# A change to a kernel

A Trainium2 kernel in raw Bass. Each change is traced through the code before it is run; then its result is given, and at the end why.

## The inputs

The reference program's inputs, by name, type and shape:

~~~text
x: float32 [16, 256, 512]
ctx_1024: float32 [16, 256, 512]
g_xattn: float32 [1]
g_ffn: float32 [1]
L0_xattn_Wq: float32 [512, 512]
L0_xattn_Wkv: float32 [512, 1024]
L0_ffn_gate_w: float32 [512, 8]
L0_ffn_gate_b: float32 [8]
L0_ffn_w1: float32 [8, 512, 512]
L0_ffn_b1: float32 [8, 512]
L0_ffn_w2: float32 [8, 512, 512]
L0_ffn_b2: float32 [8, 512]
L0_ffn_w3: float32 [8, 512, 512]
L0_ffn_b3: float32 [8, 512]
~~~

## The kernel

This version passes the check below. Parts that the changes do not touch are left out, as marked.

~~~python
from contextlib import ExitStack
import numpy as np
import concourse.bass as bass
from concourse import mybir
F32 = mybir.dt.float32
F32R = mybir.dt.float32r
I32 = mybir.dt.int32
U32 = mybir.dt.uint32
BF16 = mybir.dt.bfloat16
ALU = mybir.AluOpType
ACT = mybir.ActivationFunctionType
AX_X = mybir.AxisListType.X
P = 128
B, S, D, E = 16, 256, 512, 8
TOK = B * S
TOPK = 2
DC = D // P
RC = S // P
TILE = 352
# ... lines 20 to 24 left out
NT = (TOK * TOPK + E * (TILE - 1)) // TILE
REGION = TILES_MAX * TILE
NSLOT = E * REGION
GLO = 32
EPS = 1e-5
SCALE = 1.0 / float(np.sqrt(D))
def need(eng, sem, value):
    if not isinstance(value, int) or value > 0:
        eng.wait_ge(sem, value)
# ... lines 34 to 47 left out
QB = 32
# ... lines 49 to 52 left out
KNOWN = B - 4
EARLY = 8
# ... lines 55 to 67 left out
    for left in range(AHEAD, 0, -1):
# ... lines 69 to 71 left out
def flamingo_block(nc, x, x_t, ctx_t, g_xattn, g_ffn, wq_t, wk_t, wv, gate_w, gate_b,
# ... lines 73 to 77 left out
    rows_dram = nc.dram_tensor("rows_dram", (TILE, D), F32).ap()
# ... lines 79 to 81 left out
    with ExitStack() as ctx:
        def sem(name):
            return ctx.enter_context(nc.semaphore(name))
        def alloc(stack, name, shape, dt):
            return stack.enter_context(nc.sbuf_tensor(name, shape, dt))
# ... lines 87 to 92 left out
        tg_ffn = alloc(ctx, "tg_ffn", [P, 1], F32)
# ... lines 94 to 108 left out
        tile_onehot = alloc(ctx, "tile_onehot", [P, E, NT], F32)
        part = alloc(ctx, "part", [P, DC], F32)
        v_add = alloc(ctx, "v_add", [P, E, DC], F32)
        v_sum = alloc(ctx, "v_sum", [P, E, DC], F32)
# ... lines 113 to 190 left out
        with ExitStack() as ph:
# ... lines 192 to 198 left out
            wb = alloc(ph, "wb", [P, TILE, 2], F32)
# ... lines 200 to 207 left out
            bias = [alloc(ph, f"bias{n}", [P, DC], F32) for n in range(3)]
            idx = alloc(ph, "idx", [P, TH, 2], U32)
            nb3 = alloc(ph, "nb3", [P, DC], F32)
            wsum = alloc(ph, "wsum", [P, 1], F32)
            acc = alloc(ph, "acc", [P, DC], F32)
            h_hi1 = alloc(ph, "h_hi1", [P, DC, TILE], F32R)
            h_lo1 = alloc(ph, "h_lo1", [P, DC, TILE], F32R)
            bias_last = alloc(ph, "bias_last", [P, DC], F32)
            nb3_last = alloc(ph, "nb3_last", [P, DC], F32)
            wsum_last = alloc(ph, "wsum_last", [P, 1], F32)
            acc_last = alloc(ph, "acc_last", [P, DC], F32)
            part_last = alloc(ph, "part_last", [P, DC], F32)
# ... lines 220 to 222 left out
            h_hi, h_lo = [h_hi0, h_hi1], [h_lo0, h_lo1]
            w_hi, w_lo = [w_hi0, w_hi1, w_hi2], [w_lo0, w_lo1, w_lo2]
        with ExitStack() as ph:
            vs_rest = alloc(ph, "vs_rest", [P, DC, E], F32)
            v3 = alloc(ph, "v3", [P, DC, 3, E], BF16)
            v_rows = alloc(ph, "v_rows", [P, 2, D], F32)
            v24 = alloc(ph, "v24", [3 * E, D], BF16)
        bank = [ctx.enter_context(nc.psum_tensor(f"bank{n}", [P, 512], F32)) for n in range(8)]
# ... lines 231 to 236 left out
        def layer_banks(n, m):
            first = {(0, 0): (0, 1, 2, 6), (0, 1): (4, 5, 6, 0), (1, 0): (0, 1, 2, 3),
                     (2, 0): (4, 5, 6, 0), (1, 1): (1, 2, 3, 7)}
            own = (0, 1, 2, 3) if n == 1 else (4, 5, 6, 7)
            return [bank[b] for b in (first.get((n, m), own) if isinstance(m, int) else own)]
        def row_banks(m):
            first = {0: (1, 2, 0), 1: (4, 5, 3), 2: (1, 2, 3)}
            return [bank[b] for b in (first.get(m, (0, 1, 2)) if isinstance(m, int) else (0, 1, 2))]
        first_qa = [bank[0], bank[1], bank[2], bank[7]]
        def gate_banks(m):
            return [bank[4], bank[5]] if isinstance(m, int) and m == B - 1 else bG
# ... lines 248 to 250 left out
        R_PROB = bR[:, 256:256 + RC * E]
# ... lines 252 to 284 left out
        v_acc = sem("v_acc")
# ... lines 286 to 289 left out
        w_los = [sem(f"w_los{n}") for n in range(3)]
# ... lines 291 to 294 left out
        l_done = [sem(f"l_done{n}") for n in range(3)]
        relu_done = [sem(f"relu_done{n}") for n in range(2)]
        h_his = [sem(f"h_his{n}") for n in range(2)]
        h_los = [sem(f"h_los{n}") for n in range(2)]
        bn_step, gate_step = sem("bn_step"), sem("gate_step")
        gate_low_done = sem("gate_low_done")
# ... lines 301 to 306 stand in the diff
        NTOP, NSTEP = 6, 9
        NEARLY, NTAB = 11, 17
        waited = {name: sem(f"waited_{name}") for name in ("sp", "act", "pool", "dve", "pe")}
        def buf(m, parity):
            return m - KNOWN + 1 if isinstance(m, int) and m > KNOWN else parity
        def sends_by_end(n):
# ... lines 313 to 326 stand in the diff
            return n - pool_rows(n)
        def wait_alone(eng, name):
            eng.sem_inc(waited[name], 1)
        def tiles_in_use(eng):
            eng.wait_ge(table_step, NTAB)
# ... lines 332 to 338 left out
        def _(sp):
# ... lines 340 to 345 left out
            sp.dma_start(g_raw[:, 0:1], g_xattn.rearrange("(a n) -> a n", a=1).broadcast_to([P, 1])).then_inc(s_small, 16)
            sp.dma_start(g_raw[:, 1:2], g_ffn.rearrange("(a n) -> a n", a=1).broadcast_to([P, 1])).then_inc(s_small, 16)
# ... lines 348 to 355 left out
            def store_xn2(m):
                need(sp, xn2_ready, RC * (m + 1))
                sp.dma_start(xn2_v[bass.ds(m, 1)].rearrange("a p c d -> p a c d"),
                             xn2[:].rearrange("p (a c) d -> p a c d", a=1)).then_inc(xn2_out, 16)
            def load_gate_rows(m):
                need(sp, xn2_out, 16 * (m + 1))
                need(sp, gt_ready, m)
                for q in range(NQ):
                    rows = xn2_dram[bass.ds(m * S, S), q * P:(q + 1) * P].rearrange("(g b) d -> b g d", b=QB)
                    sp.dma_start(gate_rows[q * QB:(q + 1) * QB], rows).then_inc(gate_rows_in, 16)
            def batch(b, parity):
                if exists(b + 1, B) and not (isinstance(b, int) and b + 1 == 0):
                    need(sp, c_los, b + 1)
                    sp.dma_start(c_raw[:], ctx_t[b + 1] if isinstance(b, int) else
                                 ctx_t[bass.ds(b + 1, 1)].rearrange("a p c s -> (a p) c s")).then_inc(c_in, 16)
                if exists(b + 3, B):
# ... lines 372 to 375 left out
                    sp.dma_start(x_all[:, bass.ds(b + 3, 1)], x_v[bass.ds(b + 3, 1)].rearrange("a p c d -> p a c d")
# ... lines 377 to 379 left out
                if exists(b + 2, B) and not (isinstance(b, int) and b + 2 == 0):
                    need(sp, xt_los, b + 2)
                    sp.dma_start(xt_raw[:], x_t[b + 2] if isinstance(b, int) else
                                 x_t[bass.ds(b + 2, 1)].rearrange("a p c s -> (a p) c s")).then_inc(xt_in, 16)
# ... lines 384 to 387 left out
            def load_w(n, m):
# ... lines 389 to 391 left out
                def load():
# ... lines 393 to 395 left out
                    else:
                        for q in range(NQ):
                            rows = w_dram[0][bass.ds(e, 1), :, q].rearrange("a (i k) d -> i (a k) d", k=DC)
                            sp.dma_start(w_raw[0][q * QB:(q + 1) * QB], rows).then_inc(w_in[0], 16)
# ... lines 400 to 470 left out
            def load_quarters(m):
# ... lines 472 to 475 left out
                for q in range(NQ):
                    rows = rows_dram[:, q * P:(q + 1) * P].rearrange("(g b) d -> b g d", b=QB)
# ... lines 478 to 501 left out
            tiles = tiles_in_use(sp)
# ... lines 503 to 512 left out
        def _(pool):
# ... lines 514 to 529 left out
            def inverse_deviation(mv, rn, done, m):
                wait_alone(pool, "pool")
                pool.tensor_scalar(rn[:, 0, :], mv[:, :, 1], EPS, None, ALU.add).then_inc(done, 1)
                pool.wait_ge(done, 4 * m + 1)
                pool.tensor_tensor(rn[:, 1, :], rn[:, 0, :], mhalf[:], ALU.pow).then_inc(done, 1)
                pool.wait_ge(done, 4 * m + 2)
                wait_alone(pool, "pool")
            def norm1_scale(m):
# ... lines 538 to 540 left out
                pool.tensor_scalar(rn1[:, 2, :], rn1[:, 1, :], SCALE, None, ALU.mult).then_inc(ln1_small, 1)
                pool.tensor_scalar(rn1[:, 3, :], rn1[:, 1, :], -SCALE, None, ALU.mult).then_inc(ln1_small, 1)
            def norm2_scale(m):
# ... lines 544 to 546 left out
                pool.tensor_scalar(rn2[:, 2, :], mv2[:, :, 0], -1.0, None, ALU.mult).then_inc(ln2_small, 1)
                pool.wait_ge(ln2_small, 4 * m + 3)
                pool.tensor_tensor(rn2[:, 3, :], rn2[:, 2, :], rn2[:, 1, :], ALU.mult).then_inc(ln2_small, 1)
            def context_low(m):
                need(pool, c_his, m + 1)
                pool.tensor_tensor(c_lo[:], c_raw[:], c_hi[:].bitcast(F32), ALU.subtract).then_inc(c_los, 1)
# ... lines 553 to 574 left out
            def gather(m):
# ... lines 576 to 583 left out
                rows = xn2_dram[0:KNOWN * S] if isinstance(m, int) and m < EARLY else xn2_dram
                for c, (_, n) in enumerate(CHUNKS):
                    pool.indirect_dma_start(xg[0:n, c], None, rows,
                                            bass.IndirectOffsetOnAxis(ap=idx[0:n, c, 0:1], axis=0)
                                            ).then_inc(gathered, 16)
            def h_low(n, m):
# ... lines 590 to 592 left out
                for k in range(2):
                    pool.wait_ge(h_his[n], 2 * m + k + 1)
                    pool.tensor_tensor(h_lo[n][:, 2 * k:2 * k + 2], h[:, 2 * k:2 * k + 2],
                                       h_hi[n][:, 2 * k:2 * k + 2].bitcast(F32), ALU.subtract).then_inc(h_los[n], 1)
            for n in range(DC):
                pool.wait_ge(s_wk_hi, n + 1)
                pool.tensor_tensor(wk_lo[:, n], wk_raw[:, n], wk_hi[:, n].bitcast(F32), ALU.subtract
# ... lines 600 to 610 left out
            h_low(1, 1)
            h_low(0, 2)
            gather(4)
            def tile(j, left):
                if has_tile(3, left):
                    gather(j + 3)
# ... lines 617 to 627 stand in the diff
                need(act, nbias_ready, 2 * (m + 1))
                need(act, tp_done, m)
                for c in range(RC):
                    act.activation(pexp[:, c], bS[:, c * S:(c + 1) * S], ACT.Exp, bias=nbias[:, c:c + 1],
                                   scale=rn1[:, 2, c:c + 1], accum_out=ssum[:, c:c + 1]).then_inc(exp_done, 1)
            def xt_high(m):
                act.wait_ge(xt_in, 16 * (m + 1))
                need(act, qa_done, 2 * m)
                act.activation(by_row(xt_hi), by_token(xt_raw), ACT.Copy).then_inc(xt_his, 1)
            def v_high(m):
                need(act, pv_done, 2 * m)
                for k in range(RC):
                    need(act, v_done, 2 * m + k + 1)
                    act.activation(v_hi[:, k], bV[k][:], ACT.Copy).then_inc(v_his, 1)
            def context_high(m):
                need(act, c_in, 16 * (m + 1))
                need(act, v_done, 2 * m)
                act.activation(c_hi[:], c_raw[:], ACT.Copy).then_inc(c_his, 1)
            def pt_high(m):
                need(act, tp_done, m + 1)
                act.activation(pt_hi[:], bS[:].rearrange("p (c s) -> p c s", c=RC), ACT.Copy).then_inc(pt_his, 1)
            def gt_high_late(m):
                need(act, gate_done, m)
                act.wait_ge(gt_ready, m + 1)
                act.activation(gt_hi[:], gt_raw[:], ACT.Copy).then_inc(gt_his, 2)
            def gt_high(m):
                need(act, gate_done, m)
                for k in range(2):
                    need(act, tg_done, 2 * (m - GATE_BLOCKS) + k + 1)
                    act.activation(gt_hi[:, 2 * k:2 * k + 2], gate_banks(m)[k][:].rearrange("p (c s) -> p c s", c=2),
                                   ACT.Copy).then_inc(gt_his, 1)
            def qa_high(m):
                need(act, sc_done, m)
                if isinstance(m, int) and m == 0:
                    for n in range(DC):
                        act.wait_ge(qa_done, n // 2 + 1)
                        copied = act.activation(qa_hi[:, n], first_qa[n][:, 0:S], ACT.Copy)
# ... lines 665 to 667 left out
                for k in range(2):
                    need(act, qa_done, 2 * m + k + 1)
                    act.activation(qa_hi[:, 2 * k:2 * k + 2], bQ[k][:].rearrange("p (c s) -> p c s", c=2),
                                   ACT.Copy).then_inc(qa_his, 1)
            def gate_low(m):
                act.wait_ge(gate_done, m + 1)
                act.activation(logit_low[:], R_LOGIT_LOW, ACT.Identity, bias=gb[:, 0:1]).then_inc(gate_low_done, 1)
            def gate_exp(m):
                need(act, gmax_ready, m + 1)
                act.activation(R_LOGIT, logit[:], ACT.Exp, bias=gmax[:, 0:1], accum_out=gsum[:, 0:1]
# ... lines 678 to 735 left out
            def split_last_w(m):
                act.wait_ge(w_in[2], W_IN[2] * (m + 1))
                act.wait_ge(l_done[0], 2 * (m + 1))
                act.activation(w_hi[0][:], w_raw[2][:], ACT.Copy).then_inc(w_his[2], 1)
            def last_relu(m):
                act.wait_ge(b_in[1], 16 * (m + 1))
                act.wait_ge(l_done[0], 2 * (m + 1))
                for k in range(2):
                    act.wait_ge(l_done[1], 2 * m + k + 1)
                    act.wait_ge(h_los[0], 2 * m + k + 1)
                    for oc in range(2 * k, 2 * k + 2):
                        act.activation(h[:, oc], layer_banks(1, m)[oc][:, 0:TILE], ACT.Relu,
                                       bias=bias[1][:, oc:oc + 1]).then_inc(relu_done[1], 1)
                    act.wait_ge(relu_done[1], DC * m + 2 * k + 2)
                    act.activation(et_hi[:, 2 * k:2 * k + 2], h[:, 2 * k:2 * k + 2], ACT.Copy).then_inc(h_his[1], 1)
            def split_w(n, m):
                act.wait_ge(w_in[n], W_IN[n] * (m + 1))
                need(act, l_done[n], 2 * m)
                act.activation(w_hi[n][:], w_raw[n][:], ACT.Copy).then_inc(w_his[n], 1)
# ... lines 755 to 758 left out
            def relu_half(n, m, k):
                act.wait_ge(l_done[n], 2 * m + k + 1)
# ... lines 761 to 764 left out
                for oc in range(2 * k, 2 * k + 2):
                    act.activation(h[:, oc], layer_banks(n, m)[oc][:, 0:TILE], ACT.Relu,
                                   bias=bias[n][:, oc:oc + 1]).then_inc(relu_done[n], 1)
# ... lines 768 to 770 left out
                act.wait_ge(relu_done[n], DC * m + 2 * k + 2)
                act.activation(h_hi[n][:, 2 * k:2 * k + 2], h[:, 2 * k:2 * k + 2], ACT.Copy).then_inc(h_his[n], 1)
# ... lines 773 to 776 left out
            def et_high(m, chunks=range(TH)):
                need(act, l_done[0], 2 * m)
                if not isinstance(m, int):
                    act.wait_ge(et_ready, m - BY_BLOCKS + 1)
                    act.activation(et_hi[:], et[:], ACT.Copy).then_inc(et_his, TH)
                    return
                for c in chunks:
                    a, n = CHUNKS[c]
                    act.wait_ge(te_done, TH * m + c + 1)
                    act.activation(et_hi[:, :, a:a + n], row_banks(m)[c][:, 0:DC * n].rearrange("p (c s) -> p c s", c=DC),
                                   ACT.Copy).then_inc(et_his, 1)
# ... lines 788 to 814 left out
            def tile(j, left):
                if left == 1:
                    split_last_w(j)
                    last_relu(j)
                elif has_tile(0, left):
                    split_w(2, j)
                    relu(1, j)
                if has_tile(1, left):
                    split_w(1, j + 1)
                    relu(0, j + 1)
                if has_tile(2, left):
                    split_w(0, j + 2)
                    et_high(j + 2)
            tile(1, AHEAD + 1)
            tile_pipeline(act, tile, tiles_in_use(act))
            def v_half(k):
# ... lines 831 to 845 stand in the diff
            dve.wait_ge(s_pool_const, 5)
            dve.tensor_copy(ident_half[:], ident[:]).then_inc(s_half, 1)
            dve.tensor_copy(tri_half[:], tri[:]).then_inc(s_half, 1)
            dve.tensor_copy(iota_e[:], iota_i[:]).then_inc(s_conv, 1)
            dve.tensor_copy(ebase[:], ebase_i[:]).then_inc(s_conv, 1)
            dve.tensor_copy(jidx[:], jidx_i[:]).then_inc(s_conv, 1)
            dve.tensor_copy(base[:, 0], ebase_i[:]).then_inc(s_conv, 1)
            dve.tensor_scalar(thr[:], jidx_i[:, 0:TILES_MAX], float(TILE), None, ALU.mult).then_inc(s_conv, 1)
            dve.memset(gw[:].bitcast(F32), 0.0).then_inc(s_gw_zero, 1)
            dve.memset(v_sum[:], 0.0).then_inc(v_step, 1)
            dve.wait_ge(v_step, 1)
            dve.wait_ge(s_conv, 5)
            for n, less in enumerate((TILE, 1)):
                dve.scalar_tensor_tensor(out=thr_e[:, n], in0=thr[:].unsqueeze(1).broadcast_to([P, E, TILES_MAX]),
                                         scalar=float(less), in1=ebase[:].unsqueeze(2).broadcast_to([P, E, TILES_MAX]),
                                         op0=ALU.add, op1=ALU.add).then_inc(s_conv, 1)
            dve.tensor_scalar(first_row[:], jidx[:], float(TILE), None, ALU.mult).then_inc(s_conv, 1)
            dve.wait_ge(s_conv, 8)
            def stats(src_batch, st, mv, done, step_sem_base):
                wait_alone(dve, "dve")
                for c in range(RC):
                    dve.bn_stats(st[:, c], x_all[:, bass.ds(src_batch, 1), c].rearrange("p a d -> p (a d)")
# ... lines 868 to 870 left out
                for c in range(RC):
                    dve.bn_aggr(mv[:, c], st[:, c]).then_inc(done, 1)
            def low(dst, src, hi, done):
                dve.tensor_tensor(dst, src, hi.bitcast(F32), ALU.subtract).then_inc(done, 1)
            def two(bk):
                return bk[:].rearrange("p (c s) -> p c s", c=2)
            def exp_bias(m):
# ... lines 878 to 882 left out
                dve.tensor_tensor(nbias[:], smax[:], rn1[:, 3, :], ALU.mult).then_inc(nbias_ready, 1)
# ... lines 884 to 902 left out
            def gt_low_late(m):
                dve.wait_ge(gt_his, 2 * (m + 1))
                dve.tensor_tensor(gt_lo[:], gt_raw[:], gt_hi[:].bitcast(F32), ALU.subtract).then_inc(gt_los, 2)
# ... lines 906 to 909 left out
            def slots(m, parity):
                k = buf(m, parity)
                dve.wait_ge(rank_done, m + 1)
                dve.tensor_copy(ind24[:, bass.ds(m * S, S)], R_IND).then_inc(slot_step, 1)
                dve.tensor_tensor(base[:, 1], base[:, 0], R_TOT[:, 0:E], ALU.add).then_inc(slot_step, 1)
                dve.wait_ge(slot_step, NSTEP * m + 2)
                dve.tensor_tensor(full[:].rearrange("p c e -> p (c e)"), R_RANK,
                                  base[:].rearrange("p c e -> p (c e)"), ALU.add).then_inc(slot_step, 1)
                dve.wait_ge(slot_step, NSTEP * m + 3)
                dve.tensor_tensor(base[:, 0], base[:, 1], R_TOT[:, E:2 * E], ALU.add).then_inc(slot_step, 1)
# ... lines 920 to 922 left out
                dve.tensor_reduce(pos[:], prod[:], AX_X, ALU.add).then_inc(slot_step, 1)
# ... lines 924 to 1046 left out
            def write_table(do, first, n):
                rows = slice(first, first + n)
# ... lines 1049 to 1079 left out
            def wq_minus_mean(n):
                dve.wait_ge(s_wq_in[n], 16)
                dve.tensor_reduce(wq_mean[:, n, 0:1], wq_raw[:, n], AX_X, ALU.add).then_inc(s_wq_sum, 1)
                dve.wait_ge(s_wq_sum, n + 1)
                dve.tensor_scalar(wq_mean[:, n, 1:2], wq_mean[:, n, 0:1], -1.0 / D, None, ALU.mult).then_inc(s_wq_mean, 1)
# ... lines 1085 to 1100 left out
            def w_low(n, m):
                dve.wait_ge(w_his[n], m + 1)
                low(w_lo[n][:], w_raw[n][:], w_hi[n][:], w_los[n])
            def first_w_low(n, k):
                dve.wait_ge(w_first_hi if (n, k) == (0, 0) else w_his[n], 1)
                low(w_lo[n][:, 2 * k:2 * k + 2], w_raw[n][:, 2 * k:2 * k + 2], w_hi[n][:, 2 * k:2 * k + 2],
                    w_first_lo if k == 0 else w_los[n])
            def last_w_low(m):
                dve.wait_ge(w_his[2], m + 1)
                dve.wait_ge(l_done[0], 2 * (m + 1))
                low(w_lo[0][:], w_raw[2][:], w_hi[0][:], w_los[2])
            def last_h_rest(m):
                for k in range(2):
                    dve.wait_ge(h_his[1], 2 * m + k + 1)
                    low(et_lo[:, 2 * k:2 * k + 2], h[:, 2 * k:2 * k + 2], et_hi[:, 2 * k:2 * k + 2], h_los[1])
# ... lines 1116 to 1120 left out
            def et_low(m, chunks=range(TH)):
                if not isinstance(m, int):
                    dve.wait_ge(et_his, TH * (m + 1))
                    dve.tensor_tensor(et_lo[:], et[:], et_hi[:].bitcast(F32), ALU.subtract).then_inc(et_los, TH)
# ... lines 1125 to 1130 left out
            def h_rest(n, m, halves=range(2)):
                for k in halves:
                    dve.wait_ge(h_his[n], 2 * m + k + 1)
                    low(h_lo[n][:, 2 * k:2 * k + 2], h[:, 2 * k:2 * k + 2], h_hi[n][:, 2 * k:2 * k + 2], h_los[n])
            def weights_of(m):
                dve.wait_ge(b_in[2], 16 * (m + 1))
                dve.wait_ge(wb_in, 16 * (m + 1))
                dve.tensor_scalar(nb3[:], bias[2][:], -1.0, None, ALU.mult).then_inc(wsum_step, 1)
                dve.tensor_reduce(wsum[:], wb[:, :, 1], AX_X, ALU.add).then_inc(wsum_step, 1)
            def weights_of_last(m):
                dve.wait_ge(last_bias_in, 16)
                dve.wait_ge(last_wb_in, 16)
                dve.tensor_scalar(nb3_last[:], bias_last[:], -1.0, None, ALU.mult).then_inc(wsum_step, 1)
                dve.tensor_reduce(wsum_last[:], wb_last[:, :, 1], AX_X, ALU.add).then_inc(wsum_step, 1)
                dve.wait_ge(wsum_step, 2 * m + 2)
            def weighted(z, oc, nb, w, total):
                dve.scalar_tensor_tensor(out=z, in0=z, scalar=nb[:, oc:oc + 1], in1=w[:, :, 1], op0=ALU.max, op1=ALU.mult,
                                         accum_out=total[:, oc:oc + 1]).then_inc(tail_small, 1)
            def add_to_v(m, out, b, ws, total, cols, begun):
                need(dve, v_acc, 2 * begun)
                dve.scalar_tensor_tensor(out=out[:, cols], in0=b[:, cols], scalar=ws[:, 0:1], in1=total[:, cols],
                                         op0=ALU.mult, op1=ALU.add).then_inc(part_done, 1)
                dve.wait_ge(part_done, begun + 1)
                n = cols.stop - cols.start
                dve.tensor_tensor(v_add[:, :, cols], out[:, cols].unsqueeze(1).broadcast_to([P, E, n]),
                                  tile_onehot[:, :, bass.ds(m, 1)].broadcast_to([P, E, n]), ALU.mult
# ... lines 1157 to 1171 stand in the diff
            slots(B - 3, (B - 3) % 2)
            v_low(B - 1)
            pt_low(B - 1)
            gt_low(B - 2)
            et_low(0, range(2))
            first_w_low(0, 0)
# ... lines 1178 to 1198 left out
            weighted_sum(0)
            w_low(2, 1)
            full_table()
            w_low(1, 2)
            et_low(3)
            w_low(0, 3)
            weights_of(1)
# ... lines 1206 to 1214 stand in the diff
                    h_rest(1, j)
                if has_tile(1, left):
                    w_low(1, j + 1)
                    h_rest(0, j + 1)
                if has_tile(2, left):
                    if not isinstance(j, int):
                        transpose_blocks(j + 2)
                weights_of(j)
# ... lines 1223 to 1279 stand in the diff
            def split_product(out_ap, left, right, done=None):
                n = len(left[0])
                for i in range(n):
                    lh, ll, rh, rl = left[0][i], left[1][i], right[0][i], right[1][i]
                    pe.matmul(out_ap, lh, rh, start=(i == 0), stop=False)
                    pe.matmul(out_ap, lh, rl, start=False, stop=False)
                    last = pe.matmul(out_ap, ll, rh, start=False, stop=(i == n - 1))
                if done is not None:
                    last.then_inc(done, 1)
            def cols(hi, lo, a, width):
                return ([hi[:, c, a:a + width] for c in range(hi.shape[1])],
                        [lo[:, c, a:a + width] for c in range(lo.shape[1])])
            def transpose_rows(src, banks, done):
                for dc in range(DC):
                    for c in range(RC):
                        last = pe.transpose(banks[dc // 2][:, (dc % 2) * S + c * P:(dc % 2) * S + (c + 1) * P],
                                            src[:, c, dc::DC], ident[:])
                    if dc % 2 == 1:
                        last.then_inc(done, 1)
# ... lines 1299 to 1302 left out
            for c in range(DC):
# ... lines 1304 to 1309 left out
                for n in range(DC):
                    rows = slice(n * P, (n + 1) * P)
                    pe.matmul(bA[n][:], wq_hi[:, c, rows], wk_lo[:, c], start=False, stop=False)
                    last = pe.matmul(bA[n][:], wq_lo[:, c, rows], wk_hi[:, c], start=False, stop=(c == DC - 1))
                    if c == DC - 1:
                        last.then_inc(a_mm, 1)
            pe.wait_ge(s_pool_const, 5)
            pe.wait_ge(s_half, 2)
            def scores(m):
# ... lines 1319 to 1321 left out
                for c in range(RC):
                    split_product(bS[:, c * S:(c + 1) * S], cols(qa_hi, qa_lo, c * P, P), cols(c_hi, c_lo, 0, S),
                                  sc_done if c == RC - 1 else None)
            def values(m, c):
# ... lines 1326 to 1329 left out
                split_product(bV[c][:], cols(c_hi, c_lo, c * P, P), cols(wv_hi, wv_lo, 0, D), v_done)
            def values_with_ranks(m, c, ranked):
                need(pe, x2_done, 2 * m)
                for i in range(DC):
# ... lines 1334 to 1338 left out
                    last = pe.matmul(bV[c][:], cl, wv_hi[:, i], start=False, stop=(i == DC - 1))
                last.then_inc(v_done, 1)
            def ranks(m):
# ... lines 1342 to 1345 left out
                for c in range(RC):
                    last = pe.matmul(bR[0:3 * E, c * P:(c + 1) * P], ind3[:, c].rearrange("p r e -> p (r e)"),
                                     ident_half[:], start=True, stop=True)
                last.then_inc(rank_done, 1)
            def pt_transposes(m):
                need(pe, exp_done, RC * (m + 1))
                for k in range(RC):
                    for c in range(RC):
                        last = pe.transpose(bS[:, k * S + c * P:k * S + (c + 1) * P],
                                            pexp[:, c, k * P:(k + 1) * P], ident[:])
                last.then_inc(tp_done, 1)
# ... lines 1357 to 1362 left out
            def x_times_a(m, between=None):
                need(pe, xt_los, m + 1)
                if isinstance(m, int) and m == 0:
                    for c in range(DC):
                        pe.wait_ge(a_los, c + 1)
                        for n in range(DC):
                            rows = slice(n * P, (n + 1) * P)
# ... lines 1370 to 1372 left out
                            last = pe.matmul(out, a_lo[:, c, rows], xt_hi[:, c], start=False, stop=(c == DC - 1))
# ... lines 1374 to 1382 left out
            def gate_logits(m):
# ... lines 1384 to 1390 left out
                for i in range(1, DC):
                    last = pe.matmul(bR[0:GLO + E, 0:S], gw[:, i], gt_hi[:, i], start=False, stop=(i == DC - 1))
# ... lines 1393 to 1400 left out
            def gate_transposes(m):
                need(pe, probs_ready, m + 1)
                wait_alone(pe, "pe")
                for c in range(RC):
                    rows = slice(c, None, RC) if by_dve(m) else slice(c * P, (c + 1) * P)
                    last = pe.transpose(R_PROB[:, c * E:(c + 1) * E], probs[:, rows], ident[0:E, 0:E])
# ... lines 1407 to 1447 left out
            def layer1_first():
                need(pe, et_los, TH)
                for k in range(2):
                    pe.wait_ge(w_first_lo if k == 0 else w_los[0], 1)
                    for oc in range(2):
                        z = layer_banks(0, 0)[oc][:, 0:TILE]
                        rows = slice(oc * P, (oc + 1) * P)
                        for i in range(2 * k, 2 * k + 2):
                            pe.matmul(z, w_hi[0][:, i, rows], et_hi[:, i], start=(i == 0), stop=False)
                            pe.matmul(z, w_hi[0][:, i, rows], et_lo[:, i], start=False, stop=False)
                            last = pe.matmul(z, w_lo[0][:, i, rows], et_hi[:, i], start=False, stop=(i == DC - 1))
# ... lines 1459 to 1472 left out
            def layer2_first():
                for k in range(2):
                    pe.wait_ge(w_first_lo if k == 0 else w_los[1], 2 - k)
                    need(pe, h_los[0], k + 1)
                    for oc in range(2):
                        z = layer_banks(1, 0)[oc][:, 0:TILE]
                        rows = slice(oc * P, (oc + 1) * P)
                        for i in range(2 * k, 2 * k + 2):
                            pe.matmul(z, w_hi[1][:, i, rows], h_hi[0][:, i], start=(i == 0), stop=False)
                            pe.matmul(z, w_hi[1][:, i, rows], h_lo[0][:, i], start=False, stop=False)
                            last = pe.matmul(z, w_lo[1][:, i, rows], h_hi[0][:, i], start=False, stop=(i == DC - 1))
                last.then_inc(l_done[1], 1)
# ... lines 1485 to 1495 left out
            def layer3_half(m, k):
                need(pe, w_los[2], m + 1)
                need(pe, h_los[1], 2 * (m + 1))
                need(pe, relu_done[0], DC * (m + 1) + (3 if k == 0 and isinstance(m, int) and m == 0 else 2 + 2 * k))
                layer_half(2, m, k)
            def layer3_piece(out, oc, chunks, w3, src):
                rows = slice(oc * P, (oc + 1) * P)
                z = out[:, 0:TILE]
                for i in chunks:
                    pe.matmul(z, w3[0][:, i, rows], src[0][:, i], start=(i == 0), stop=False)
                    pe.matmul(z, w3[0][:, i, rows], src[1][:, i], start=False, stop=False)
                    last = pe.matmul(z, w3[1][:, i, rows], src[0][:, i], start=False, stop=(i == DC - 1))
                if chunks[-1] == DC - 1:
                    last.then_inc(last_done, 1)
            def row_transposes(m, chunks=range(TH)):
                need(pe, gathered, 16 * TH * (m + 1))
                for c in chunks:
# ... lines 1513 to 1518 left out
                    elif isinstance(m, int) and m == 2:
                        need(pe, relu_done[1], 2 + c)
                    else:
                        need(pe, relu_done[1], DC * (m - 2) + c + 1)
                    for dc in range(DC):
                        last = pe.transpose(row_banks(m)[c][:, dc * n:(dc + 1) * n], xg[0:n, c, dc::DC],
                                            ident[0:n, 0:n])
                    last.then_inc(te_done, 1)
# ... lines 1527 to 1544 left out
            gate_logits(B - 1)
            layer1_half(1, 0)
            layer1_half(1, 1)
            gate_transposes(B - 1)
            row_transposes(2)
            layer3_half(0, 0)
# ... lines 1551 to 1556 stand in the diff
                if has_tile(1, left):
                    layer1_half(j + 1, 0)
# ... lines 1559 to 1567 stand in the diff
            tiles = tiles_in_use(pe)
            tile_pipeline(pe, tile, tiles)
            last = tiles - 1
# ... lines 1571 to 1579 stand in the diff
                for n in numbers:
                    pe.wait_ge(v24_ready, n // B + 1)
                    if n >= 4 and by_pool(n - 4):
                        pe.wait_ge(res_copied, pool_rows(n - 3))
                    elif n >= 4:
                        pe.wait_ge(res_dve, dve_rows(n - 3))
                    k = n // B
                    for c in range(RC):
                        r = (n % B) * RC + c
# ... lines 1589 to 1613 stand in the diff
    lead = a.shape[:-2]
    a = a.reshape(*lead, a.shape[-2] // P, P, a.shape[-1])
    return np.ascontiguousarray(np.swapaxes(a, -3, -2))
def kernel(x, ctx_1024, g_xattn, g_ffn, L0_xattn_Wq, L0_xattn_Wkv, L0_ffn_gate_w, L0_ffn_gate_b,
           L0_ffn_w1, L0_ffn_b1, L0_ffn_w2, L0_ffn_b2, L0_ffn_w3, L0_ffn_b3):
    import concourse.bacc as _bacc
# ... lines 1620 to 1642 left out
    xn2_dram = nc.dram_tensor("xn2_dram", (TOK, D), F32).ap()
# ... lines 1644 to 1648 left out
~~~

## The check

Each version is built for the chip and then run in the instruction-level simulator with its race detector on. The run must end, and the outputs must be finite and agree with the reference within bounds. A version can fail by a data race, a semaphore race, a deadlock, NaN or inf, wrong values, a read of memory that it has not written, or a refusal by the build. The simulator fills memory that was never written with NaN and refuses most reads of bytes that still belong to an earlier tile. The race detector takes semaphore waits and drains, with what follows from them, as order. Queue order serves between TensorE's matmuls and transposes, except in the row-tile case below; on another engine it does not order a compute instruction's write after an earlier compute instruction's read, whatever the distance. It also counts as data races, when nothing orders them, two engines on one PSUM bank and 32-partition quadrant, reads included; two matmuls from different row tiles of one tiling mode into one bank and quadrant; and two Pool instructions in which different Q7 cores both read or both write the same 16 partitions, the cores being counted from each operand's start partition. A wait on an engine's compute instruction covers its earlier compute instructions. Most reads of SBUF or PSUM bytes last written under another tensor's name are refused, padding included.

## Change 1, to the kernel above

~~~diff
--- before.py
+++ after.py
@@ -301,6 +301,7 @@
         tail_small, wsum_step, part_done = sem("tail_small"), sem("wsum_step"), sem("part_done")
         v_step, vt_done, v24_ready = sem("v_step"), sem("vt_done"), sem("v24_ready")
         last_done = sem("last_done")
+        v_pool = sem("v_pool")
         last_bias_in, last_wb_in = sem("last_bias_in"), sem("last_wb_in")
         o_done, out_sent = sem("o_done"), sem("out_sent")
         res_dve, res_copied, res_pool = sem("res_dve"), sem("res_copied"), sem("res_pool")
@@ -313,14 +314,15 @@
             return sum(1 for m in range(B) if buf(m, m % 2) == n)
         UNITS = 2 * B
         LAST_SUM = 12
-        unit_banks = [bank[n] for n in (4, 5, 6, 0)]
+        V_POOL = 13
+        unit_banks = [bank[n] for n in (4, 0, 5, 6)]
         def unit_rows(n):
             k = n // B
             return x_all[:, n % B, :, k * D // 2:(k + 1) * D // 2]
         def unit_sum(n):
             return unit_banks[n % 4][:].rearrange("p (c d) -> p c d", c=RC)
         def by_pool(n):
-            return n % 4 == 3
+            return n in (2, 5, 8) or (n > B and n % 3 == 2)
         def pool_rows(n):
             return sum(1 for i in range(n) if by_pool(i))
         def dve_rows(n):
@@ -617,11 +619,52 @@
             tiles = tiles_in_use(pool)
             pool.wait_ge(xn2_out, 16 * B)
             tile_pipeline(pool, tile, tiles)
-            for n in filter(by_pool, range(UNITS)):
-                pool.wait_ge(res_copied, pool_rows(n + 1))
-                rows = unit_rows(n)
-                pool.tensor_tensor(rows, v_rows[:, (n // 4) % 2].rearrange("p (c d) -> p c d", c=RC), rows, ALU.add
-                                   ).then_inc(res_pool, 1)
+            def add_units(units):
+                for n in filter(by_pool, units):
+                    pool.wait_ge(res_copied, pool_rows(n + 1))
+                    rows = unit_rows(n)
+                    pool.tensor_tensor(rows, v_rows[:, pool_rows(n) % 2].rearrange("p (c d) -> p c d", c=RC), rows, ALU.add
+                                       ).then_inc(res_pool, 1)
+            half = slice(2, DC)
+            v_half = v_sum[:, :, half]
+            v_turn = v_half.rearrange("p e c -> p c e")
+            def by_expert(t):
+                return t[:, half].unsqueeze(1).broadcast_to([P, E, 2])
+            def of_tile(m):
+                return tile_onehot[:, :, bass.ds(m, 1)].broadcast_to([P, E, 2])
+            def second_half():
+                pool.wait_ge(v_acc, 2 * tiles)
+                wait_alone(pool, "pool")
+                pool.tensor_scalar(part[:, half], bias[2][:, half], wsum[:, 0:1], None, ALU.mult).then_inc(v_pool, 1)
+                pool.tensor_scalar(part_last[:, half], bias_last[:, half], wsum_last[:, 0:1], None, ALU.mult
+                                   ).then_inc(v_pool, 1)
+                pool.wait_ge(v_pool, 2)
+                pool.wait_ge(tail_small, DC * (tiles - 2) + 6)
+                pool.tensor_tensor(part[:, half], part[:, half], acc[:, half], ALU.add).then_inc(v_pool, 1)
+                pool.wait_ge(v_pool, 3)
+                pool.tensor_tensor(v_add[:, :, half], by_expert(part), of_tile(tiles - 2), ALU.mult).then_inc(v_pool, 1)
+                pool.wait_ge(v_pool, 4)
+                pool.tensor_tensor(v_half, v_half, v_add[:, :, half], ALU.add).then_inc(v_pool, 1)
+                pool.wait_ge(tail_small, DC * tiles)
+                pool.tensor_tensor(part_last[:, half], part_last[:, half], acc_last[:, half], ALU.add).then_inc(v_pool, 1)
+                pool.wait_ge(v_pool, 6)
+                pool.tensor_tensor(v_add[:, :, half], by_expert(part_last), of_tile(tiles - 1), ALU.mult
+                                   ).then_inc(v_pool, 1)
+                pool.wait_ge(v_pool, 7)
+                pool.tensor_tensor(v_half, v_half, v_add[:, :, half], ALU.add).then_inc(v_pool, 1)
+                pool.wait_ge(v_pool, 8)
+                pool.tensor_scalar(vs_rest[:, half], v_turn, tg_ffn[:, 0:1], None, ALU.mult).then_inc(v_pool, 1)
+                pool.wait_ge(v_pool, 9)
+                pool.tensor_copy(v3[:, half, 0], vs_rest[:, half]).then_inc(v_pool, 1)
+                pool.wait_ge(v_pool, 10)
+                pool.tensor_tensor(vs_rest[:, half], vs_rest[:, half], v3[:, half, 0], ALU.subtract).then_inc(v_pool, 1)
+                pool.wait_ge(v_pool, 11)
+                pool.tensor_copy(v3[:, half, 1], vs_rest[:, half]).then_inc(v_pool, 1)
+                pool.wait_ge(v_pool, 12)
+                pool.tensor_tensor(v3[:, half, 2], vs_rest[:, half], v3[:, half, 1], ALU.subtract).then_inc(v_pool, 1)
+            add_units(range(B))
+            second_half()
+            add_units(range(B, UNITS))
         @block.scalar
         def _(act):
             def exp(m):
@@ -831,15 +874,16 @@
                 act.wait_ge(vt_done, k + 1)
                 if k == 1:
                     act.wait_ge(o_done, B)
-                act.activation(v24[:, k * D // 2:(k + 1) * D // 2], bank[k][0:3 * E, 0:D // 2], ACT.Copy
+                act.activation(v24[:, k * D // 2:(k + 1) * D // 2], bank[1][0:3 * E, k * D // 2:(k + 1) * D // 2], ACT.Copy
                                ).then_inc(v24_ready, 1)
-            v_half(0)
-            for n in filter(by_pool, range(UNITS)):
-                act.wait_ge(o_done, n + 1)
-                need(act, res_pool, pool_rows(n) - 1)
-                act.activation(v_rows[:, (n // 4) % 2], unit_banks[n % 4][:], ACT.Copy).then_inc(res_copied, 1)
-                if n == B - 1:
-                    v_half(1)
+            def copy_units(units):
+                for n in filter(by_pool, units):
+                    act.wait_ge(o_done, n + 1)
+                    need(act, res_pool, pool_rows(n) - 1)
+                    act.activation(v_rows[:, pool_rows(n) % 2], unit_banks[n % 4][:], ACT.Copy).then_inc(res_copied, 1)
+            for k in range(2):
+                v_half(k)
+                copy_units(range(k * B, (k + 1) * B))
         @block.vector
         def _(dve):
             dve.wait_ge(s_iota, 6)
@@ -1157,15 +1201,13 @@
                                   ).then_inc(v_acc, 1)
                 dve.wait_ge(v_acc, 2 * begun + 1)
                 dve.tensor_tensor(v_sum[:, :, cols], v_sum[:, :, cols], v_add[:, :, cols], ALU.add).then_inc(v_acc, 1)
-            def weighted_cols(m, cols):
+            def weighted_sum(m):
                 dve.wait_ge(wsum_step, 2 * m + 2)
-                for oc in range(cols.start, cols.stop):
+                for oc in range(DC):
                     if oc % 2 == 0:
                         dve.wait_ge(l_done[2], 2 * m + oc // 2 + 1)
                     weighted(layer_banks(2, m)[oc][:, 0:TILE], oc, nb3, wb, acc)
                     dve.wait_ge(tail_small, DC * m + oc + 1)
-            def weighted_sum(m):
-                weighted_cols(m, slice(0, DC))
                 add_to_v(m, part, bias[2], wsum, acc, slice(0, DC), m)
             exp_bias(B - 1)
             two_best(B - 3)
@@ -1206,9 +1248,6 @@
             weighted_sum(1)
             def tile(j, left):
                 if left == 1:
-                    last_w_low(j)
-                    last_h_rest(j)
-                    weights_of_last(j)
                     return
                 if has_tile(0, left):
                     w_low(2, j)
@@ -1223,57 +1262,59 @@
                 if has_tile(2, left):
                     w_low(0, j + 2)
                     et_low(j + 2)
-                if left == 2:
-                    weighted_cols(j, slice(0, 2))
-                    add_to_v(j, part, bias[2], wsum, acc, slice(0, 2), j)
-                else:
+                if left > 2:
                     weighted_sum(j)
             tiles = tiles_in_use(dve)
             tile_pipeline(dve, tile, tiles)
             last, before_last = tiles - 1, tiles - 2
-            first, second = slice(0, 2), slice(2, DC)
-            z_second = [bank[6], bank[7]]
-            z_last = [bank[4], bank[5], bank[2], bank[3]]
-            def rest_of_sum(oc, done):
+            first = slice(0, 2)
+            z_before = [bank[4], bank[5], bank[6], bank[7]]
+            z_last = [bank[4], bank[0], bank[2], bank[3]]
+            dve.wait_ge(wsum_step, 2 * before_last + 2)
+            def sum_before(oc, done):
                 dve.wait_ge(last_done, done)
-                weighted(z_second[oc - 2][:, 0:TILE], oc, nb3, wb, acc)
+                weighted(z_before[oc][:, 0:TILE], oc, nb3, wb, acc)
             def last_sum(oc, done):
                 dve.wait_ge(last_done, done)
                 weighted(z_last[oc][:, 0:TILE], oc, nb3_last, wb_last, acc_last)
-            def v_parts(k):
-                c = first if k == 0 else second
-                half = v_sum[:, :, c].rearrange("p e c -> p c e")
-                dve.tensor_scalar(v3[:, c, 0], half, tg_ffn[:, 0:1], None, ALU.mult).then_inc(v_step, 1)
-                dve.wait_ge(v_step, 4 * k + 2)
-                dve.scalar_tensor_tensor(out=vs_rest[:, c], in0=half, scalar=tg_ffn[:, 0:1], in1=v3[:, c, 0],
+            def v_parts():
+                half = v_sum[:, :, first].rearrange("p e c -> p c e")
+                dve.tensor_scalar(v3[:, first, 0], half, tg_ffn[:, 0:1], None, ALU.mult).then_inc(v_step, 1)
+                dve.wait_ge(v_step, 2)
+                dve.scalar_tensor_tensor(out=vs_rest[:, first], in0=half, scalar=tg_ffn[:, 0:1], in1=v3[:, first, 0],
                                          op0=ALU.mult, op1=ALU.subtract).then_inc(v_step, 1)
-                dve.wait_ge(v_step, 4 * k + 3)
-                dve.tensor_copy(v3[:, c, 1], vs_rest[:, c]).then_inc(v_step, 1)
-                dve.wait_ge(v_step, 4 * k + 4)
-                dve.tensor_tensor(v3[:, c, 2], vs_rest[:, c], v3[:, c, 1], ALU.subtract).then_inc(v_step, 1)
+                dve.wait_ge(v_step, 3)
+                dve.tensor_copy(v3[:, first, 1], vs_rest[:, first]).then_inc(v_step, 1)
+                dve.wait_ge(v_step, 4)
+                dve.tensor_tensor(v3[:, first, 2], vs_rest[:, first], v3[:, first, 1], ALU.subtract).then_inc(v_step, 1)
             def add_units(units):
                 for n in units:
                     if not by_pool(n):
                         dve.wait_ge(o_done, n + 1)
                         rows = unit_rows(n)
                         dve.tensor_tensor(rows, unit_sum(n), rows, ALU.add).then_inc(res_dve, 1)
-            sums = DC * before_last + 2
-            rest_of_sum(2, 1)
-            last_sum(0, 2)
-            last_sum(1, 3)
-            dve.wait_ge(tail_small, sums + 3)
-            add_to_v(last, part_last, bias_last, wsum_last, acc_last, first, tiles - 1)
+            sums = DC * before_last
+            dve.wait_ge(tail_small, sums)
+            sum_before(0, 1)
+            last_w_low(last)
+            last_h_rest(last)
+            weights_of_last(last)
+            sum_before(1, 2)
+            dve.wait_ge(tail_small, sums + 2)
+            add_to_v(before_last, part, bias[2], wsum, acc, first, before_last)
+            last_sum(0, 3)
+            last_sum(1, 4)
+            dve.wait_ge(tail_small, sums + 4)
+            add_to_v(last, part_last, bias_last, wsum_last, acc_last, first, last)
             dve.wait_ge(v_acc, 2 * tiles)
-            v_parts(0)
-            rest_of_sum(3, 4)
-            last_sum(2, 5)
-            add_units(range(0, LAST_SUM))
-            last_sum(3, 6)
-            dve.wait_ge(tail_small, sums + 6)
-            add_to_v(before_last, part, bias[2], wsum, acc, second, tiles)
-            add_to_v(last, part_last, bias_last, wsum_last, acc_last, second, tiles + 1)
-            dve.wait_ge(v_acc, 2 * tiles + 4)
-            v_parts(1)
+            v_parts()
+            sum_before(2, 5)
+            add_units(range(0, 4))
+            sum_before(3, 6)
+            add_units(range(4, 8))
+            last_sum(2, 7)
+            add_units(range(8, LAST_SUM))
+            last_sum(3, 8)
             add_units(range(LAST_SUM, UNITS))
         @block.tensor
         def _(pe):
@@ -1551,6 +1592,8 @@
             ranks(B - 1)
             layer3_half(0, 1)
             def tile(j, left):
+                if left == 1:
+                    return
                 if has_tile(0, left):
                     layer2_half(j, 0, left)
                     layer2_half(j, 1, left)
@@ -1559,9 +1602,8 @@
                     layer1_half(j + 1, 1)
                 if has_tile(2, left) and isinstance(j, int):
                     row_transposes(j + 2)
-                if left > 1:
+                if left > 2:
                     layer3_half(j, 0)
-                if left > 2:
                     layer3_half(j, 1)
             tile(1, AHEAD + 1)
             pe.wait_ge(et_los, TH * BY_BLOCKS)
@@ -1571,9 +1613,12 @@
             before_w, before_h = (w_hi[2], w_lo[2]), (h_hi[1], h_lo[1])
             last_w, last_h = (w_hi[0], w_lo[0]), (et_hi, et_lo)
             def v_turned(k):
-                pe.wait_ge(v_step, 4 * k + 5)
+                if k == 0:
+                    pe.wait_ge(v_step, 5)
+                else:
+                    pe.wait_ge(v_pool, V_POOL)
                 for c in range(2):
-                    turned = pe.matmul(bank[k][0:3 * E, c * P:(c + 1) * P],
+                    turned = pe.matmul(bank[1][0:3 * E, (2 * k + c) * P:(2 * k + c + 1) * P],
                                        v3[:, 2 * k + c].rearrange("p r e -> p (r e)"), ident_half[:], start=True, stop=True)
                 turned.then_inc(vt_done, 1)
             def units(numbers):
@@ -1589,25 +1634,49 @@
                         added = pe.matmul(unit_banks[n % 4][:, c * D // 2:(c + 1) * D // 2], ind24[:, r * P:(r + 1) * P],
                                           v24[:, k * D // 2:(k + 1) * D // 2], start=True, stop=True)
                     added.then_inc(o_done, 1)
+            pe.wait_ge(w_los[2], tiles - 1)
+            pe.wait_ge(h_los[1], 2 * (tiles - 1))
+            pe.wait_ge(relu_done[0], DC * last + 2)
+            layer3_piece(bank[4], 0, range(DC), before_w, before_h)
+            pe.wait_ge(w_los[1], tiles)
+            pe.wait_ge(relu_done[1], DC * last)
+            for k in range(2):
+                pe.wait_ge(h_los[0], 2 * last + k + 1)
+                for oc in range(DC):
+                    z = layer_banks(1, last)[oc][:, 0:TILE]
+                    rows = slice(oc * P, (oc + 1) * P)
+                    for i in range(2 * k, 2 * k + 2):
+                        pe.matmul(z, w_hi[1][:, i, rows], h_hi[0][:, i], start=(i == 0), stop=False)
+                        pe.matmul(z, w_hi[1][:, i, rows], h_lo[0][:, i], start=False, stop=False)
+                        end = pe.matmul(z, w_lo[1][:, i, rows], h_hi[0][:, i], start=False, stop=(i == DC - 1))
+                    if k == 1 and oc % 2 == 1:
+                        end.then_inc(l_done[1], 1)
+            pe.wait_ge(relu_done[0], DC * tiles)
+            layer3_piece(bank[5], 1, range(DC), before_w, before_h)
+            pe.wait_ge(w_los[2], tiles)
+            pe.wait_ge(tail_small, DC * (tiles - 2) + 1)
+            for k in range(2):
+                pe.wait_ge(h_los[1], 2 * last + k + 1)
+                for oc in range(2):
+                    layer3_piece(bank[4 - 4 * oc], oc, range(2 * k, 2 * k + 2), last_w, last_h)
             layer3_piece(bank[6], 2, range(DC), before_w, before_h)
-            pe.wait_ge(w_los[2], tiles)
-            pe.wait_ge(tail_small, DC * (tiles - 2) + 2)
-            for k in range(2):
-                need(pe, h_los[1], 2 * last + k + 1)
-                for oc in range(2):
-                    layer3_piece(bank[4 + oc], oc, range(2 * k, 2 * k + 2), last_w, last_h)
-            layer3_piece(bank[7], 3, range(DC), before_w, before_h)
-            layer3_piece(bank[2], 2, range(3), last_w, last_h)
+            layer3_piece(bank[7], 3, range(2), before_w, before_h)
             v_turned(0)
-            layer3_piece(bank[2], 2, range(3, DC), last_w, last_h)
-            layer3_piece(bank[3], 3, range(0, 1), last_w, last_h)
-            units(range(0, 2))
-            layer3_piece(bank[3], 3, range(1, 2), last_w, last_h)
+            layer3_piece(bank[7], 3, range(2, 3), before_w, before_h)
+            units(range(0, 1))
+            layer3_piece(bank[7], 3, range(3, DC), before_w, before_h)
+            units(range(1, 2))
+            layer3_piece(bank[2], 2, range(1), last_w, last_h)
             units(range(2, 3))
-            layer3_piece(bank[3], 3, range(2, 3), last_w, last_h)
+            layer3_piece(bank[2], 2, range(1, 2), last_w, last_h)
+            pe.wait_ge(tail_small, DC * (tiles - 2) + 5)
             units(range(3, 4))
-            layer3_piece(bank[3], 3, range(3, DC), last_w, last_h)
-            units(range(4, B))
+            layer3_piece(bank[2], 2, range(2, DC), last_w, last_h)
+            units(range(4, 6))
+            layer3_piece(bank[3], 3, range(2), last_w, last_h)
+            units(range(6, 8))
+            layer3_piece(bank[3], 3, range(2, DC), last_w, last_h)
+            units(range(8, B))
             v_turned(1)
             units(range(B, UNITS))
 def _chunks(a):
~~~

### Trace

1. Hunks in diff order.
 - A new semaphore `v_pool`.
 - `V_POOL = 13`; `unit_banks` goes from banks (4,5,6,0) to (4,0,5,6); `by_pool` selects a new set.
 - Pool: `add_units` indexes `v_rows` by `pool_rows(n) % 2`, and `second_half` sums columns 2:4 of `part`, `part_last`, `v_add`, `v_sum`, `vs_rest`, `v3`.
 - ACT: `v_half` reads bank 1 for both k; `copy_units` is split around it.
 - DVE: `weighted_cols` folds into `weighted_sum`; the left==1 work and the left==2 sums move to the tail; `v_parts` covers columns 0:2 only.
 - PE: tile left==1 returns; left==2 drops `layer3_half(j, 0)`; the tail holds layer 2 of the last tile and all layer 3 pieces; `v_turned` writes bank 1 only.

2. Do the `last_done` numbers match? A piece increments only if `chunks[-1] == DC - 1`. PE order gives bank4/oc0 =1, bank5/oc1 =2, the last tile's k=1 pieces bank4 =3 and bank0 =4, bank6 =5, bank7 `range(3, DC)` =6, bank2 `range(2, DC)` =7, bank3 `range(2, DC)` =8. DVE waits `sum_before` 1, 2, `last_sum` 3, 4, `sum_before` 5, 6, `last_sum` 7, 8, on `z_before` 4,5,6,7 and `z_last` 4,0,2,3. Each number names the right bank.

3. `tail_small` begins the tail at DC*(tiles-2) and rises by one per sum, so columns 2 and 3 of `acc` land at +5 and +6, and those of `acc_last` at +7 and +8 = DC*tiles. Pool waits +6 before reading `acc[:, half]` and DC*tiles before `acc_last[:, half]`. Both fit.

4. Removed increments: `l_done[2]` now stops at 2*before_last. Printed waiters: `split_w(2, m)` needs 2*m with m at most before_last, and `weighted_sum(m)` runs for left > 2 only. Neither asks for more. Waits in lines 761 to 764 and on SP are left out.

5. Layer 2 of the last tile. Banks: `layer_banks(1, last)` has a non-int m, so 0..3. Their prior reader is the relu of before_last, closed by `pe.wait_ge(relu_done[1], DC * last)`. Operands are closed by `w_los[1]` at tiles and `h_los[0]` at 2*last+k+1. `l_done[1]` rises after oc 1 and oc 3 at k=1, giving 2*last+1 and +2, which `last_relu` awaits. ACT then reads banks 0,1 while PE writes 2,3, so different banks. Each oc has its own bank, so the groups left open across k do not clear one another.

6. Bank reuse for layer 3. Bank 4 held layer 1 of the last tile: `relu_done[0]` at DC*last+2 covers oc 0 and 1. Bank 5 waits DC*tiles, which covers 5, 6, 7. The last tile's oc0 reuses bank 4 after `tail_small` +1, which is `sum_before(0)`. Its oc1 uses bank 0, read by `last_relu`; `h_los[1]` at 2*last+1 follows `h_his[1]`, which follows the relus of oc 0,1. Banks 2 and 3 follow the 2*last+2 wait, and bank 1 was read in the first half.

7. Can DVE and PE block each other there? DVE: `sum_before(0,1)`, `last_w_low`, `last_h_rest`, `weights_of_last`, `sum_before(1,2)`. PE reaches layer 2 needing only `w_los[1]` and `h_los[0]` from DVE's left==2 trip, so `last_relu` runs and `last_h_rest` gets `h_his[1]`. PE's bank5 piece needs nothing later. No cycle.
 The last tile's split writes `w_hi[0]`, `w_lo[0]`, `et_hi`, `et_lo`, not `w_hi[2]`, `w_lo[2]`, `h_hi[1]`, `h_lo[1]`, so the deferred before_last pieces keep their operands; `l_done[0]` at 2*(m+1) frees the overwritten set.

8. Unit banks: unit 0 in bank 4, 1 in bank 0, 2 in bank 5, 3 in bank 6. Units wait for `v24_ready`, behind `v_turned(0)` and DVE `v_step` 5, issued after DVE waited `v_acc` 2*tiles. Thus `last_sum(0)`, `last_sum(1)` and `sum_before(1)` are complete. Unit 3 needs `sum_before(2)`: the line `pe.wait_ge(tail_small, DC * (tiles - 2) + 5)` stands before it.

9. `by_pool` gives 2, 5, 8, 17, 20, 23, 26, 29. Slots 0,1,0,1,... Copy of 8 needs `res_pool` at 3-2=1, which is unit 2 added. Unit 6 needs `res_copied` 1, unit 9 needs 2, unit 12 needs 3; unit 7 needs `dve_rows(4)`=3 (units 0,1,3); unit 15 needs `dve_rows(12)`=9, the units DVE adds before `last_sum(3, 8)`. Unit 21 needs `res_copied` 4, with copy 17 asking `res_pool` 2. All reachable.

10. Is the cross-engine tail acyclic? DVE's first four units need `o_done` 4; unit 3 needs +5, issued earlier as `sum_before(2, 5)`. Bank 7 ends before unit 1, so `sum_before(3, 6)` follows. Units 4..7 need DVE counts at most 3. Bank2 ends before units(4), bank3 before units(8). Pool runs units 2, 5, 8, then `second_half`; ACT copies those three, then waits in `v_half(1)`; PE waits `v_pool` 13 after unit 15, which needs neither.

11. `v_pool` count: part 1, part_last 2, add 3, v_add 4, v_half 5, part_last 6, v_add 7, v_half 8, vs_rest 9, v3[0] 10, rest 11, v3[1] 12, v3[2] 13. Instruction 6 is issued without waiting for 5, but reaching 6 requires both; instruction 7 overwrites `v_add` after wait 6, so 5's read is over. Every later dependent pair has its own wait, which the Trainium skill's GPSIMD page asks for between Q7 cores only, so these are stricter. All operands start at partition 0 and lie in SBUF.

12. New Pool reads. `bias[2]`, `bias_last`, `wsum`, `wsum_last`, `tile_onehot` were waited for or written by DVE before its last `v_acc` increment, and Pool waits `v_acc` 2*tiles. `tg_ffn` has its writer left out; an early ACT or DVE write lies behind DVE's `h_his` waits or its own queue. `v_sum` columns 2:4 are disjoint from what `v_parts` reads. In the tail DVE's `v_add` columns are 0:2.

13. Bank 1 in two halves: `v_turned(1)` has start=True in the bank ACT read in `v_half(0)`; PE waited `v24_ready` 1 in its units, so that read is over. By the PSUM page, `first_mm` clears bits and not data. ACT's second read waits `vt_done` 2 and no PE write to bank 1 follows.

14. Aliasing: `vs_rest`, `v3`, `v_rows`, `v24` reuse space of the earlier stack, whose first tensors (lines 192 to 198) are left out. `v24` may now be written while bank 7 pieces still read the before_last operands. Formerly bank 7 preceded `v_turned(0)`, though DVE's `v3` writes were already unordered with it. Which tensors lie there is not printed, so this stays a small risk.

15. Operand shapes: `by_expert` [P,E,2], `of_tile` [P,E,2], `v_turn` [P,2,E] with `vs_rest[:, half]`; the bf16 start of `v3[:, half]` is at 96 bytes, aligned. `tiles` is Pool's own register value. These build as the DVE forms do.

16. Weighing: counts, banks and cycles close. The riskiest new access is Pool's update of `v_sum[:, :, 2:4]` and its `acc` reads, closed by `pool.wait_ge(v_acc, 2 * tiles)` and `pool.wait_ge(tail_small, DC * (tiles - 2) + 6)`. A data race through unseen aliasing or an unseen wait is the next likeliest. The forecast is a pass.

Verdict before the run: it passes the check (chance of passing: 82 in 100).

### Result

The version passed the check.

## Why change 1 passed

A near version deadlocked:

~~~text
DeadlockException: Deadlock detected!
simulate(): machine quiescent with 21 timeline(s) still parked — deadlock:
  core 0 I-1841: parked on SemWait { wait: SyncWait { sync_type: semaphore, id: 227, ant_name: Some("res_dve"), wait_mode: sem_ge_imm, wait_value: Some(14), wait_reg: None }, receive_overhead_ns: 0 }
  core 0 I-2448: parked on SemWait { wait: SyncWait { sync_type: semaphore, id: 228, ant_name: Some("res_copied"), wait_mode: sem_ge_imm, wait_value: Some(4), wait_reg: None }, receive_overhead_ns: 35 }
[cut]
~~~

From that version to this one:

~~~diff
--- before.py
+++ after.py
@@ -635,4 +635,5 @@
             def second_half():
                 pool.wait_ge(v_acc, 2 * tiles)
+                wait_alone(pool, "pool")
                 pool.tensor_scalar(part[:, half], bias[2][:, half], wsum[:, 0:1], None, ALU.mult).then_inc(v_pool, 1)
                 pool.tensor_scalar(part_last[:, half], bias_last[:, half], wsum_last[:, 0:1], None, ALU.mult
@@ -876,11 +877,12 @@
                 act.activation(v24[:, k * D // 2:(k + 1) * D // 2], bank[1][0:3 * E, k * D // 2:(k + 1) * D // 2], ACT.Copy
                                ).then_inc(v24_ready, 1)
-            v_half(0)
-            for n in filter(by_pool, range(UNITS)):
-                act.wait_ge(o_done, n + 1)
-                need(act, res_pool, pool_rows(n) - 1)
-                act.activation(v_rows[:, pool_rows(n) % 2], unit_banks[n % 4][:], ACT.Copy).then_inc(res_copied, 1)
-                if n == B - 1:
-                    v_half(1)
+            def copy_units(units):
+                for n in filter(by_pool, units):
+                    act.wait_ge(o_done, n + 1)
+                    need(act, res_pool, pool_rows(n) - 1)
+                    act.activation(v_rows[:, pool_rows(n) % 2], unit_banks[n % 4][:], ACT.Copy).then_inc(res_copied, 1)
+            for k in range(2):
+                v_half(k)
+                copy_units(range(k * B, (k + 1) * B))
         @block.vector
         def _(dve):
~~~

The easiest place to break is ACT's second call of `v_half`. `by_pool` used to be `n % 4 == 3`, which took unit 15. It now takes 2, 5, 8, 17, 20, 23, 26 and 29, so unit 15, which is `B - 1`, is no longer among them.

The near version still called `v_half(1)` under `if n == B - 1:` inside `for n in filter(by_pool, range(UNITS)):`. No trip met that condition, so `v24_ready` stayed at 1. PE's `pe.wait_ge(v24_ready, n // B + 1)` asks for 2 at unit 16, so `o_done` stopped at 16.

The message fits. `res_dve` 14 is `dve_rows(17)`, the count that DVE's addition of unit 16 completes. The only printed wait for it is PE's before unit 20, which PE cannot have reached while it stands at unit 16, so I-1841 is probably a wait in a left-out line. `res_copied` 4 is `pool_rows(18)`, asked by PE before unit 21 and by Pool before adding unit 17; for the same reason I-2448 fits Pool's wait. Both lie behind unit 16. The printed part does not show the `v24_ready` wait itself, but the code leaves that wait unmet.

The passing version runs `v_half(k)` and then `copy_units(range(k * B, (k + 1) * B))` for each k, whichever units `by_pool` picks. The rule comes from the code: a semaphore wait needs an increment that is really issued.

On a chip. No chip run of this version is shown, and a pass in the simulator leaves that open.

The trace in hindsight. The forecast was right. Steps 9 and 10 decided it: the unit list, and "ACT copies those three, then waits in v_half(1)". They do not say that the old `n == B - 1` test would have missed unit 15, and step 16 put the main risk in Pool's `v_sum` update instead.

Step 7 is false in "needing only `w_los[1]` and `h_los[0]` from DVE's left==2 trip": the bank 4 piece stands first and also needs `w_los[2]` at tiles-1 and `h_los[1]` at 2*(tiles-1). That same trip's `w_low(2, j)` and `h_rest(1, j)` give them, so no cycle arises.

Steps 4, 12 and 14 rested on left-out lines, and step 15's "These build as the DVE forms do" was a guess. The pass settles the build and, in the simulator, the aliasing doubt.

To carry over. When a change alters which units a filter selects, check every action tied to one particular unit number inside the filtered loop, and that the increments it issues still reach the values waited for.
